# A change to a kernel

A Trainium2 kernel in raw Bass. Each change is traced through the code before it is run; then its result is given, and at the end why.

## The reference

~~~python
import numpy as np
import jax
import jax.numpy as jnp
def _softmax(x, axis=-1):
    return jax.nn.softmax(x, axis=axis)
def _gelu(x):
    return jax.nn.gelu(x, approximate=True)
def _silu(x):
    return jax.nn.silu(x)
def _sigmoid(x):
    return jax.nn.sigmoid(x)
def _layernorm(x, axis=-1, eps=1e-05):
    m = jnp.mean(x, axis=axis, keepdims=True)
    v = jnp.var(x, axis=axis, keepdims=True)
    return (x - m) / jnp.sqrt(v + eps)
def _scatter_add(tgt, idx, src, axis=0):
    return tgt.at[idx].add(src)
def _segment_sum(src, seg, n):
    return jax.ops.segment_sum(src, seg, n)
kernel_name = 'mk_adj_preln_d1_adj_r2_30725a'
def setup_inputs(seed: int=0):
    np.random.seed(seed)
    _w = jnp.asarray
    def _rec_inputs():
        import jax
        import jax.numpy as jnp
        _gk = jax.random.key(seed)
        x = -0.0005207 + 1.001 * jax.random.normal(jax.random.fold_in(_gk, 1), (8192, 128), jnp.float32)
        _a = jax.random.bernoulli(jax.random.fold_in(_gk, 2), 0.00195312, (8192, 8192))
        _a = jnp.logical_or(_a, jnp.swapaxes(_a, -1, -2))
        _a = jnp.logical_or(_a, jnp.eye(8192, dtype=bool))
        _af = _a.astype(jnp.float32)
        _af = _af * jax.random.uniform(jax.random.fold_in(_gk, 3), (8192, 8192), jnp.float32, 0.05, 1)
        adj = _af
        return (x, adj)
    x, adj = _rec_inputs()
    def _L0_gnn_setup():
        import jax, jax.numpy as jnp
        import numpy as np
        ALPHA = 0.1
        N, F = (8192, 128)
        key = jax.random.key(seed)
        k1, k2, k3 = jax.random.split(key, 3)
        x = jax.random.normal(k1, (N, F), dtype=jnp.float32)
        adj = jax.random.uniform(k2, (N, N), dtype=jnp.float32)
        h = jax.random.normal(k3, (N, F), dtype=jnp.float32)
        return {'x': x, 'adj': adj, 'h': h}
    _L0_gnn_all = _L0_gnn_setup()
    _L0_gnn_in = {k: v for k, v in _L0_gnn_all.items() if k in ('h',)}
    del _L0_gnn_all
    return {'x': x, 'adj': adj, 'L0_gnn_h': _L0_gnn_in['h']}
def reference(x, adj, L0_gnn_h):
    import jax
    import jax.numpy as jnp
    def _L0_gnn_ref(x, adj, h):
        import jax, jax.numpy as jnp
        import numpy as np
        ALPHA = 0.1
        N, F = (8192, 128)
        return (1.0 - ALPHA) * (adj @ x) + ALPHA * h
    h = jnp.maximum(_layernorm(x, axis=-1), 0.0)
    x = x + _L0_gnn_ref(h, adj, L0_gnn_h)
    return x
_drawn_inputs = setup_inputs
def setup_inputs(seed=0):
    import zlib
    import numpy as np
    out = dict(_drawn_inputs(seed))
    spreads = {}
    factors = {'L0_gnn_h': 3.787}
    for name, (base, spread) in spreads.items():
        noise = np.random.default_rng([zlib.crc32(name.encode()), seed]).standard_normal(out[name].shape)
        drawn = base * np.exp(spread * noise) if base else spread * noise
        out[name] = jnp.asarray(drawn.astype(out[name].dtype))
    for name, factor in factors.items():
        out[name] = (out[name] * factor).astype(out[name].dtype)
    return out
~~~

## The kernel

This version passes the check below.

~~~python
from contextlib import ExitStack
import concourse.bass as bass
from concourse import mybir
N, F = 8192, 128
P = 128
BLOCKS = N // P
SEG = 512
CHUNKS = N // SEG
QUAD = 4
PIECE = QUAD * SEG
ALPHA = 0.1
EPS = 1e-5
WIDE = 8
QUADS = WIDE // QUAD
WIDE_PIECES = BLOCKS * QUADS
TALL_PIECES = BLOCKS // QUAD
PIECES = WIDE_PIECES + (CHUNKS - WIDE) * TALL_PIECES
RAW_SLOTS, SPLIT_SLOTS = 8, 3
RING = 3
PARTS = {0: 4, 1: 4, 2: 2, 3: 2, 4: 2, 5: 2}
PART_SEMS = sum(PARTS.values())
GROUP_SIZES = [1, 1, 2] + [4] * 15
GROUPS = [(sum(GROUP_SIZES[:g]), sum(GROUP_SIZES[:g + 1])) for g in range(len(GROUP_SIZES))]
GROUP_MAX = max(GROUP_SIZES)
FIRST_STEADY = 4
def steady(g):
    return GROUPS[g][0] * QUADS - 12
LOAD_X = {0: [0, 1], 1: [2], 2: [3]}
for _g in range(FIRST_STEADY, len(GROUPS)):
    LOAD_X.setdefault(steady(_g) - 1, []).append(_g)
FINISH = [(0, WIDE_PIECES), (1, WIDE_PIECES + 3)]
for _j in range(1, CHUNKS - WIDE):
    FINISH.append((WIDE + _j - 1, WIDE_PIECES + TALL_PIECES * _j + 1))
    if _j + 1 < WIDE:
        FINISH.append((_j + 1, WIDE_PIECES + TALL_PIECES * _j + 8))
FINISH.append((CHUNKS - 1, PIECES))
FINISH_AT = {at: n for n, (_, at) in enumerate(FINISH)}
TURN_OF = {c: n for n, (c, _) in enumerate(FINISH)}
WARM_UP = 9
def parts(q):
    n = PARTS.get(q, 1)
    width = PIECE // n
    return [(i, slice(i * width, (i + 1) * width)) for i in range(n)]
def parts_through(q, part=None):
    own = PARTS.get(q, 1) if part is None else part + 1
    return sum(PARTS.get(k, 1) for k in range(q)) + own
def part_of(q, seg):
    return seg * PARTS.get(q, 1) // QUAD
def group_of(block):
    return next(g for g, (a, b) in enumerate(GROUPS) if a <= block < b)
def pieces_of_chunk(c):
    if c < WIDE:
        return WIDE_PIECES - QUADS + c // QUAD + 1
    return WIDE_PIECES + (c - WIDE + 1) * TALL_PIECES
def build(nc, x, adj_wide, adj_tall, res, out):
    fp32, fp32r, bf16 = mybir.dt.float32, mybir.dt.float32r, mybir.dt.bfloat16
    ALU = mybir.AluOpType
    ACT = mybir.ActivationFunctionType
    ctx = ExitStack()
    with ctx:
        def sb(name, shape, dt=fp32):
            return ctx.enter_context(nc.sbuf_tensor(name, shape, dt))
        def sem(name):
            return ctx.enter_context(nc.semaphore(name))
        h_hi = sb("h_hi", [P, BLOCKS, F], fp32r)
        h_lo = sb("h_lo", [P, BLOCKS, F], fp32r)
        raw = sb("raw", [P, RAW_SLOTS, PIECE])
        a_hi = sb("a_hi", [P, SPLIT_SLOTS, PIECE], fp32r)
        a_lo = sb("a_lo", [P, SPLIT_SLOTS, PIECE], fp32r)
        x_sb = sb("x_sb", [P, RING, GROUP_MAX, F])
        h_full = sb("h_full", [P, RING, GROUP_MAX, F])
        res_sb = sb("res_sb", [P, 2, 2, SEG])
        residual = sb("residual", [P, SEG])
        finished = sb("finished", [P, 2, SEG])
        stats = sb("stats", [P, BLOCKS, 6])
        mean_var = sb("mean_var", [P, BLOCKS, 2])
        minus_mean = sb("minus_mean", [P, BLOCKS])
        var_eps = sb("var_eps", [P, BLOCKS])
        exponent = sb("exponent", [P, GROUP_MAX])
        rstd = sb("rstd", [P, BLOCKS])
        shift = sb("shift", [P, BLOCKS])
        warm = sb("warm", [P, SEG], bf16)
        acc = ctx.enter_context(nc.psum_tensor("acc", [P, WIDE, SEG], fp32))
        x_landed = [sem(f"x_landed{g}") for g in range(len(GROUPS))]
        part_landed = [sem(f"part_landed{i}") for i in range(PART_SEMS)]
        raw_landed = [sem(f"raw_landed{s}") for s in range(RAW_SLOTS)]
        res_landed = [sem(f"res_landed{s}") for s in range(2)]
        stored = [sem(f"stored{s}") for s in range(2)]
        warm_ready = sem("warm_ready")
        exponent_ready = sem("exponent_ready")
        stats_ready = sem("stats_ready")
        mean_var_ready = sem("mean_var_ready")
        var_eps_ready = sem("var_eps_ready")
        rstd_ready = sem("rstd_ready")
        scale_ready = sem("scale_ready")
        h_full_ready = sem("h_full_ready")
        h_hi_ready = sem("h_hi_ready")
        h_lo_ready = sem("h_lo_ready")
        first_hi_ready = sem("first_hi_ready")
        hi_ready = sem("hi_ready")
        lo_ready = sem("lo_ready")
        piece_used = sem("piece_used")
        residual_ready = sem("residual_ready")
        finished_ready = sem("finished_ready")
        def landed_turn(q):
            return sum(1 for k in range(q % RAW_SLOTS, q + 1, RAW_SLOTS) if k not in PARTS)
        block = ctx.enter_context(nc.Block())
        def wait_landed(engine, q, i):
            if q in PARTS:
                engine.wait_ge(part_landed[parts_through(q, i) - 1], 16)
            else:
                engine.wait_ge(raw_landed[q % RAW_SLOTS], 16 * landed_turn(q))
        def load_piece(sp, q, i, cols):
            source = (adj_wide[q // QUADS, q % QUADS, :, cols] if q < WIDE_PIECES else
                      adj_tall[(q - WIDE_PIECES) // TALL_PIECES, (q - WIDE_PIECES) % TALL_PIECES, :, cols])
            landed = part_landed[parts_through(q, i) - 1] if q in PARTS else raw_landed[q % RAW_SLOTS]
            sp.dma_start(raw[:, q % RAW_SLOTS, cols], source).then_inc(landed, 16)
        @block.sync
        def _(sp):
            def load_x(g):
                a, b = GROUPS[g]
                if g >= RING:
                    sp.wait_ge(h_full_ready, g - RING + 1)
                sp.dma_start(x_sb[:, g % RING, 0:b - a, :], x[:, a:b, :]).then_inc(x_landed[g], 16)
            def load_residual(n):
                if n >= 2:
                    sp.wait_ge(residual_ready, n - 1)
                sp.dma_start(res_sb[:, n % 2, :, :], res[FINISH[n][0], :, :, :]).then_inc(res_landed[n % 2], 16)
            def store(n):
                sp.wait_ge(finished_ready, n + 1)
                sp.dma_start(out[FINISH[n][0], :, :], finished[:, n % 2, :]).then_inc(stored[n % 2], 16)
            for q in range(PIECES):
                for g in LOAD_X.get(q, []):
                    load_x(g)
                if q >= RAW_SLOTS:
                    sp.wait_ge(lo_ready, parts_through(q - RAW_SLOTS))
                if q:
                    for i, cols in parts(q):
                        load_piece(sp, q, i, cols)
                if q in FINISH_AT:
                    load_residual(FINISH_AT[q])
                if q == PIECES - 8:
                    load_residual(len(FINISH) - 1)
                if q - 9 in FINISH_AT:
                    store(FINISH_AT[q - 9])
            last = len(FINISH) - 1
            sp.wait_ge(finished_ready, last + 1)
            sp.dma_start(out[FINISH[last][0], :, 0:SEG // 2],
                         finished[:, last % 2, 0:SEG // 2]).then_inc(stored[last % 2], 16)
            sp.wait_ge(finished_ready, last + 2)
            sp.dma_start(out[FINISH[last][0], :, SEG // 2:SEG],
                         finished[:, last % 2, SEG // 2:SEG]).then_inc(stored[last % 2], 16)
            sp.wait_ge(stored[(last + 1) % 2], 16 * ((last + 1) // 2))
            sp.wait_ge(stored[last % 2], 16 * (last // 2 + 2))
        @block.gpsimd
        def _(pool):
            nc.gpsimd.memset(warm[:, :], 0.0).then_inc(warm_ready, 1)
            nc.gpsimd.memset(exponent[:, :], -0.5).then_inc(exponent_ready, 1)
            pool.wait_ge(exponent_ready, 1)
            for g, (a, b) in enumerate(GROUPS):
                pool.wait_ge(mean_var_ready, g + 1)
                nc.gpsimd.tensor_scalar(var_eps[:, a:b], mean_var[:, a:b, 1], EPS, None,
                                        ALU.add).then_inc(var_eps_ready, 1)
                nc.gpsimd.tensor_scalar(minus_mean[:, a:b], mean_var[:, a:b, 0], -1.0, None, ALU.mult)
                pool.wait_ge(var_eps_ready, g + 1)
                nc.gpsimd.tensor_tensor(rstd[:, a:b], var_eps[:, a:b], exponent[:, 0:b - a],
                                        ALU.pow).then_inc(rstd_ready, 1)
                pool.wait_ge(rstd_ready, g + 1)
                nc.gpsimd.tensor_tensor(shift[:, a:b], minus_mean[:, a:b], rstd[:, a:b],
                                        ALU.mult).then_inc(scale_ready, 1)
        @block.scalar
        def _(act):
            def normalise(g, first, count):
                a, b = GROUPS[g]
                if first == 0:
                    act.wait_ge(scale_ready, g + 1)
                    if g >= RING:
                        act.wait_ge(h_lo_ready, g - RING + 1)
                for k in range(first, first + count):
                    last = nc.scalar.activation(h_full[:, g % RING, k, :], x_sb[:, g % RING, k, :], ACT.Relu,
                                                bias=shift[:, a + k:a + k + 1], scale=rstd[:, a + k:a + k + 1])
                if first + count == b - a:
                    last.then_inc(h_full_ready, 1)
            def high_h(g):
                a, b = GROUPS[g]
                act.wait_ge(h_full_ready, g + 1)
                nc.scalar.activation(h_hi[:, a:b, :], h_full[:, g % RING, 0:b - a, :],
                                     ACT.Copy).then_inc(h_hi_ready, 1)
            for i, cols in parts(0):
                load_piece(act, 0, i, cols)
            normalise(0, 0, 1)
            high_h(0)
            normalise(1, 0, 1)
            high_h(1)
            for q in range(1, PIECES):
                for i, cols in parts(q):
                    wait_landed(act, q, i)
                    if i == 0 and q >= SPLIT_SLOTS:
                        act.wait_ge(piece_used, q - SPLIT_SLOTS + 1)
                    nc.scalar.activation(a_hi[:, q % SPLIT_SLOTS, cols], raw[:, q % RAW_SLOTS, cols],
                                         ACT.Copy).then_inc(hi_ready, 1)
                if q == 1:
                    normalise(2, 0, 2)
                    high_h(2)
                if q == 5:
                    normalise(3, 0, 2)
                if q == 6:
                    normalise(3, 2, 2)
                    high_h(3)
                for g in range(FIRST_STEADY, len(GROUPS)):
                    if q == steady(g) + 8:
                        normalise(g, 0, 2)
                    if q == steady(g) + 9:
                        normalise(g, 2, 2)
                    if q == steady(g) + 10:
                        high_h(g)
        @block.vector
        def _(dve):
            summed = [0]
            def statistics(g, first, count):
                a, b = GROUPS[g]
                if first == 0:
                    dve.wait_ge(x_landed[g], 16)
                for k in range(first, first + count):
                    last = nc.vector.bn_stats(stats[:, a + k, :], x_sb[:, g % RING, k, :])
                if first + count == b - a:
                    last.then_inc(stats_ready, 1)
            def aggregate(g):
                a, b = GROUPS[g]
                dve.wait_ge(stats_ready, g + 1)
                for k in range(a, b):
                    last = nc.vector.bn_aggr(mean_var[:, k, :], stats[:, k, :])
                last.then_inc(mean_var_ready, 1)
            def low_h(g):
                a, b = GROUPS[g]
                dve.wait_ge(h_hi_ready, g + 1)
                nc.vector.tensor_tensor(h_lo[:, a:b, :], h_full[:, g % RING, 0:b - a, :],
                                        h_hi[:, a:b, :].bitcast(fp32), ALU.subtract).then_inc(h_lo_ready, 1)
            def low_a(q):
                for i, cols in parts(q):
                    if q == 0:
                        dve.wait_ge(first_hi_ready, i + 1)
                    else:
                        dve.wait_ge(hi_ready, parts_through(q, i) - PARTS[0])
                    if i == 0 and q >= SPLIT_SLOTS:
                        dve.wait_ge(piece_used, q - SPLIT_SLOTS + 1)
                    nc.vector.tensor_tensor(a_lo[:, q % SPLIT_SLOTS, cols], raw[:, q % RAW_SLOTS, cols],
                                            a_hi[:, q % SPLIT_SLOTS, cols].bitcast(fp32),
                                            ALU.subtract).then_inc(lo_ready, 1)
            def add_residual(n):
                if n:
                    dve.wait_ge(finished_ready, n)
                dve.wait_ge(res_landed[n % 2], 16 * (n // 2 + 1))
                nc.vector.scalar_tensor_tensor(out=residual[:, :], in0=res_sb[:, n % 2, 1, :], scalar=ALPHA,
                                               in1=res_sb[:, n % 2, 0, :], op0=ALU.mult,
                                               op1=ALU.add).then_inc(residual_ready, 1)
            def finish(n, cols):
                c = FINISH[n][0]
                if cols.start == 0:
                    dve.wait_ge(residual_ready, n + 1)
                    dve.wait_ge(piece_used, pieces_of_chunk(c))
                    if n >= 2:
                        dve.wait_ge(stored[n % 2], 16 * (n // 2))
                nc.vector.scalar_tensor_tensor(out=finished[:, n % 2, cols], in0=acc[:, c % WIDE, cols],
                                               scalar=1.0 - ALPHA, in1=residual[:, cols], op0=ALU.mult,
                                               op1=ALU.add).then_inc(finished_ready, 1)
            statistics(0, 0, 1)
            aggregate(0)
            statistics(1, 0, 1)
            aggregate(1)
            for i, cols in parts(0):
                wait_landed(dve, 0, i)
                nc.vector.tensor_copy(a_hi[:, 0, cols], raw[:, 0, cols]).then_inc(first_hi_ready, 1)
            low_h(0)
            for q in range(PIECES):
                low_a(q)
                if q == 0:
                    low_h(1)
                    statistics(2, 0, 2)
                    aggregate(2)
                if q == 2:
                    low_h(2)
                    statistics(3, 0, 2)
                if q == 3:
                    statistics(3, 2, 2)
                    aggregate(3)
                if q == 7:
                    low_h(3)
                for g in range(FIRST_STEADY, len(GROUPS)):
                    at = steady(g)
                    if at <= q < at + 4:
                        statistics(g, q - at, 1)
                    if q == at + 4:
                        aggregate(g)
                    if q == at + 11:
                        low_h(g)
                if q in FINISH_AT:
                    finish(FINISH_AT[q], slice(0, SEG))
                if q + 2 in FINISH_AT:
                    add_residual(FINISH_AT[q + 2])
            last = len(FINISH) - 1
            finish(last, slice(0, SEG // 2))
            finish(last, slice(SEG // 2, SEG))
        @block.tensor
        def _(pe):
            def wait_hi(q, i):
                if q == 0:
                    pe.wait_ge(first_hi_ready, i + 1)
                else:
                    pe.wait_ge(hi_ready, parts_through(q, i) - PARTS[0])
            pe.wait_ge(warm_ready, 1)
            for _ in range(WARM_UP):
                nc.tensor.matmul(acc[:, WIDE - 1, :], warm[:, 0:P], warm[:, :], start=True, stop=True)
            for q in range(WIDE_PIECES):
                k, quad = q // QUADS, q % QUADS
                slot, g = q % SPLIT_SLOTS, group_of(k)
                if k == GROUPS[g][0] and quad == 0:
                    pe.wait_ge(h_hi_ready, g + 1)
                for j in range(QUAD):
                    cols = slice(j * SEG, (j + 1) * SEG)
                    wait_hi(q, part_of(q, j))
                    nc.tensor.matmul(acc[:, quad * QUAD + j, :], h_hi[:, k, :], a_hi[:, slot, cols],
                                     start=(k == 0), stop=False)
                if k == GROUPS[g][0] and quad == 0:
                    pe.wait_ge(h_lo_ready, g + 1)
                for j in range(QUAD):
                    cols = slice(j * SEG, (j + 1) * SEG)
                    nc.tensor.matmul(acc[:, quad * QUAD + j, :], h_lo[:, k, :], a_hi[:, slot, cols],
                                     start=False, stop=False)
                for j in range(QUAD):
                    cols = slice(j * SEG, (j + 1) * SEG)
                    pe.wait_ge(lo_ready, parts_through(q, part_of(q, j)))
                    last = nc.tensor.matmul(acc[:, quad * QUAD + j, :], h_hi[:, k, :], a_lo[:, slot, cols],
                                            start=False, stop=(k == BLOCKS - 1))
                last.then_inc(piece_used, 1)
            for q in range(WIDE_PIECES, PIECES):
                c, p = WIDE + (q - WIDE_PIECES) // TALL_PIECES, (q - WIDE_PIECES) % TALL_PIECES
                slot, bank = q % SPLIT_SLOTS, acc[:, c % WIDE, :]
                if p == 0:
                    pe.wait_ge(finished_ready, TURN_OF[c % WIDE] + 1)
                wait_hi(q, 0)
                for b in range(QUAD):
                    k, cols = p * QUAD + b, slice(b * SEG, (b + 1) * SEG)
                    nc.tensor.matmul(bank, h_hi[:, k, :], a_hi[:, slot, cols], start=(k == 0), stop=False)
                    nc.tensor.matmul(bank, h_lo[:, k, :], a_hi[:, slot, cols], start=False, stop=False)
                pe.wait_ge(lo_ready, parts_through(q))
                for b in range(QUAD):
                    k, cols = p * QUAD + b, slice(b * SEG, (b + 1) * SEG)
                    last = nc.tensor.matmul(bank, h_hi[:, k, :], a_lo[:, slot, cols], start=False,
                                            stop=(k == BLOCKS - 1))
                last.then_inc(piece_used, 1)
def kernel(x, adj, L0_gnn_h):
    import numpy as np
    import concourse.bacc as bacc
    from concourse.bass_utils import run_bass_kernel_spmd
    x, adj, h0 = np.asarray(x), np.asarray(adj), np.asarray(L0_gnn_h)
    wide = WIDE * SEG
    adj_wide = np.ascontiguousarray(
        adj[:wide].reshape(QUADS, QUAD, SEG, BLOCKS, P).transpose(3, 0, 4, 1, 2)
    ).reshape(BLOCKS, QUADS, P, PIECE)
    adj_tall = np.ascontiguousarray(
        adj[wide:].reshape(CHUNKS - WIDE, SEG, TALL_PIECES, QUAD, P).transpose(0, 2, 4, 3, 1)
    ).reshape(CHUNKS - WIDE, TALL_PIECES, P, PIECE)
    x_t = x.reshape(CHUNKS, SEG, F).transpose(0, 2, 1)
    h0_t = h0.reshape(CHUNKS, SEG, F).transpose(0, 2, 1)
    arrays = {
        "x_dram": np.ascontiguousarray(x.reshape(BLOCKS, P, F).transpose(1, 0, 2)),
        "wide_dram": adj_wide,
        "tall_dram": adj_tall,
        "res_dram": np.ascontiguousarray(np.stack([x_t, h0_t], axis=2)),
    }
    nc = bacc.Bacc("TRN2", target_bir_lowering=False, num_devices=1)
    ins = [nc.dram_tensor(name, a.shape, mybir.dt.from_np(a.dtype), kind="ExternalInput").ap()
           for name, a in arrays.items()]
    out = nc.dram_tensor("out_dram", (CHUNKS, F, SEG), mybir.dt.float32, kind="ExternalOutput").ap()
    build(nc, *ins, out)
    result = run_bass_kernel_spmd(nc, [arrays], core_ids=[0]).results[0]["out_dram"]
    return np.ascontiguousarray(result.reshape(CHUNKS, F, SEG).transpose(0, 2, 1)).reshape(N, F)
~~~

## The check

Each version is built for the chip and then run in the instruction-level simulator with its race detector on. The run must end, and the outputs must be finite and agree with the reference within bounds. A version can fail by a data race, a semaphore race, a deadlock, NaN or inf, wrong values, a read of memory that it has not written, or a refusal by the build. The simulator fills memory that was never written with NaN and refuses most reads of bytes that still belong to an earlier tile.

## Change 1, to the kernel above

~~~diff
--- before.py
+++ after.py
@@ -15,19 +15,31 @@
 WIDE_PIECES = BLOCKS * QUADS
 TALL_PIECES = BLOCKS // QUAD
 PIECES = WIDE_PIECES + (CHUNKS - WIDE) * TALL_PIECES
-RAW_SLOTS, SPLIT_SLOTS = 8, 3
-RING = 3
-PARTS = {0: 4, 1: 4, 2: 2, 3: 2, 4: 2, 5: 2}
+NATIVE = QUADS
+RAW_SLOTS, SPLIT_SLOTS = 6, 3
+PARTS = {0: 4, 1: 4}
+PARTS.update({_q: 2 for _q in range(2, 10)})
 PART_SEMS = sum(PARTS.values())
-GROUP_SIZES = [1, 1, 2] + [4] * 15
-GROUPS = [(sum(GROUP_SIZES[:g]), sum(GROUP_SIZES[:g + 1])) for g in range(len(GROUP_SIZES))]
-GROUP_MAX = max(GROUP_SIZES)
-FIRST_STEADY = 4
-def steady(g):
-    return GROUPS[g][0] * QUADS - 12
-LOAD_X = {0: [0, 1], 1: [2], 2: [3]}
-for _g in range(FIRST_STEADY, len(GROUPS)):
-    LOAD_X.setdefault(steady(_g) - 1, []).append(_g)
+UNIT = 4
+UNITS = BLOCKS // UNIT
+X_RING, H_RING = 6, 4
+GROUPS = [(0, 1), (1, 4), (4, 8), (8, 12), (12, 16)] + [(_b, _b + 8) for _b in range(16, BLOCKS, 8)]
+STATS_AT, AGGREGATE_AT, SHIFT_AT, SCALE_AT, LOW_H_AT, LOAD_X_AT = {}, {}, {}, {}, {}, {}
+for _g, (_a, _b) in enumerate(GROUPS):
+    if _g < 3:
+        continue
+    _single = _b - _a == UNIT
+    _d = 5 if _g == 3 else 2 * _a - 12 if _single else 2 * _a - 19
+    for _k in range(_a, _b):
+        STATS_AT[_d + _k - _a] = _k
+    _end = _d + _b - _a
+    AGGREGATE_AT[_end] = _g
+    SHIFT_AT[_end + 1] = _g
+    for _u in range(_a // UNIT, _b // UNIT):
+        _s = _end + 3 + 2 * (_u - _a // UNIT)
+        SCALE_AT[_s], SCALE_AT[_s + 1] = (_u, 0), (_u, 1)
+        LOW_H_AT[_s + 2] = _u
+        LOAD_X_AT[_d - 1 + 4 * (_u - _a // UNIT)] = _u
 FINISH = [(0, WIDE_PIECES), (1, WIDE_PIECES + 3)]
 for _j in range(1, CHUNKS - WIDE):
     FINISH.append((WIDE + _j - 1, WIDE_PIECES + TALL_PIECES * _j + 1))
@@ -36,18 +48,23 @@
 FINISH.append((CHUNKS - 1, PIECES))
 FINISH_AT = {at: n for n, (_, at) in enumerate(FINISH)}
 TURN_OF = {c: n for n, (c, _) in enumerate(FINISH)}
-WARM_UP = 9
+RES_RING = 8
+RES_LOAD_AT, RES_SUM_AT = {}, {}
+for _n, (_, _at) in enumerate(FINISH):
+    RES_LOAD_AT[12 + 12 * _n if _n < RES_RING else _at - 5] = _n
+    RES_SUM_AT[20 + 12 * _n if _n < RES_RING else _at - 2] = _n
+WARM_UP = 12
 def parts(q):
     n = PARTS.get(q, 1)
     width = PIECE // n
     return [(i, slice(i * width, (i + 1) * width)) for i in range(n)]
-def parts_through(q, part=None):
-    own = PARTS.get(q, 1) if part is None else part + 1
-    return sum(PARTS.get(k, 1) for k in range(q)) + own
+def part_number(q, i):
+    return sum(PARTS.get(k, 1) for k in range(q)) + i
+def split_through(q, i=None):
+    own = PARTS.get(q, 1) if i is None else i + 1
+    return sum(PARTS.get(k, 1) for k in range(NATIVE, q)) + own
 def part_of(q, seg):
     return seg * PARTS.get(q, 1) // QUAD
-def group_of(block):
-    return next(g for g, (a, b) in enumerate(GROUPS) if a <= block < b)
 def pieces_of_chunk(c):
     if c < WIDE:
         return WIDE_PIECES - QUADS + c // QUAD + 1
@@ -67,24 +84,23 @@
         raw = sb("raw", [P, RAW_SLOTS, PIECE])
         a_hi = sb("a_hi", [P, SPLIT_SLOTS, PIECE], fp32r)
         a_lo = sb("a_lo", [P, SPLIT_SLOTS, PIECE], fp32r)
-        x_sb = sb("x_sb", [P, RING, GROUP_MAX, F])
-        h_full = sb("h_full", [P, RING, GROUP_MAX, F])
-        res_sb = sb("res_sb", [P, 2, 2, SEG])
-        residual = sb("residual", [P, SEG])
+        x_sb = sb("x_sb", [P, X_RING * UNIT, F])
+        h_full = sb("h_full", [P, H_RING * UNIT, F])
+        res_sb = sb("res_sb", [P, 2, SEG])
+        residual = sb("residual", [P, RES_RING, SEG])
         finished = sb("finished", [P, 2, SEG])
         stats = sb("stats", [P, BLOCKS, 6])
         mean_var = sb("mean_var", [P, BLOCKS, 2])
-        minus_mean = sb("minus_mean", [P, BLOCKS])
         var_eps = sb("var_eps", [P, BLOCKS])
-        exponent = sb("exponent", [P, GROUP_MAX])
+        exponent = sb("exponent", [P, 2 * UNIT])
         rstd = sb("rstd", [P, BLOCKS])
         shift = sb("shift", [P, BLOCKS])
         warm = sb("warm", [P, SEG], bf16)
         acc = ctx.enter_context(nc.psum_tensor("acc", [P, WIDE, SEG], fp32))
-        x_landed = [sem(f"x_landed{g}") for g in range(len(GROUPS))]
+        x_landed = [sem(f"x_landed{n}") for n in range(UNITS + 1)]
         part_landed = [sem(f"part_landed{i}") for i in range(PART_SEMS)]
         raw_landed = [sem(f"raw_landed{s}") for s in range(RAW_SLOTS)]
-        res_landed = [sem(f"res_landed{s}") for s in range(2)]
+        res_landed = sem("res_landed")
         stored = [sem(f"stored{s}") for s in range(2)]
         warm_ready = sem("warm_ready")
         exponent_ready = sem("exponent_ready")
@@ -92,11 +108,12 @@
         mean_var_ready = sem("mean_var_ready")
         var_eps_ready = sem("var_eps_ready")
         rstd_ready = sem("rstd_ready")
+        positive_ready = sem("positive_ready")
         scale_ready = sem("scale_ready")
+        first_h_ready = sem("first_h_ready")
         h_full_ready = sem("h_full_ready")
         h_hi_ready = sem("h_hi_ready")
         h_lo_ready = sem("h_lo_ready")
-        first_hi_ready = sem("first_hi_ready")
         hi_ready = sem("hi_ready")
         lo_ready = sem("lo_ready")
         piece_used = sem("piece_used")
@@ -104,45 +121,53 @@
         finished_ready = sem("finished_ready")
         def landed_turn(q):
             return sum(1 for k in range(q % RAW_SLOTS, q + 1, RAW_SLOTS) if k not in PARTS)
-        block = ctx.enter_context(nc.Block())
         def wait_landed(engine, q, i):
             if q in PARTS:
-                engine.wait_ge(part_landed[parts_through(q, i) - 1], 16)
+                engine.wait_ge(part_landed[part_number(q, i)], 16)
             else:
                 engine.wait_ge(raw_landed[q % RAW_SLOTS], 16 * landed_turn(q))
-        def load_piece(sp, q, i, cols):
-            source = (adj_wide[q // QUADS, q % QUADS, :, cols] if q < WIDE_PIECES else
-                      adj_tall[(q - WIDE_PIECES) // TALL_PIECES, (q - WIDE_PIECES) % TALL_PIECES, :, cols])
-            landed = part_landed[parts_through(q, i) - 1] if q in PARTS else raw_landed[q % RAW_SLOTS]
-            sp.dma_start(raw[:, q % RAW_SLOTS, cols], source).then_inc(landed, 16)
+        def in_x(k):
+            return k % (X_RING * UNIT)
+        def in_h(k):
+            return k % (H_RING * UNIT)
+        block = ctx.enter_context(nc.Block())
         @block.sync
         def _(sp):
-            def load_x(g):
-                a, b = GROUPS[g]
-                if g >= RING:
-                    sp.wait_ge(h_full_ready, g - RING + 1)
-                sp.dma_start(x_sb[:, g % RING, 0:b - a, :], x[:, a:b, :]).then_inc(x_landed[g], 16)
+            def load_x(n, a, b):
+                if a >= X_RING * UNIT:
+                    sp.wait_ge(h_full_ready, a // UNIT - X_RING + 1)
+                sp.dma_start(x_sb[:, in_x(a):in_x(a) + b - a, :], x[:, a:b, :]).then_inc(x_landed[n], 16)
+            def load_piece(q):
+                if q >= RAW_SLOTS + NATIVE:
+                    sp.wait_ge(lo_ready, split_through(q - RAW_SLOTS))
+                elif q >= RAW_SLOTS:
+                    sp.wait_ge(piece_used, q - RAW_SLOTS + 1)
+                for i, cols in parts(q):
+                    source = (adj_wide[q // QUADS, q % QUADS, :, cols] if q < WIDE_PIECES else
+                              adj_tall[(q - WIDE_PIECES) // TALL_PIECES, (q - WIDE_PIECES) % TALL_PIECES, :, cols])
+                    landed = part_landed[part_number(q, i)] if q in PARTS else raw_landed[q % RAW_SLOTS]
+                    sp.dma_start(raw[:, q % RAW_SLOTS, cols], source).then_inc(landed, 16)
             def load_residual(n):
-                if n >= 2:
-                    sp.wait_ge(residual_ready, n - 1)
-                sp.dma_start(res_sb[:, n % 2, :, :], res[FINISH[n][0], :, :, :]).then_inc(res_landed[n % 2], 16)
+                if n:
+                    sp.wait_ge(residual_ready, n)
+                sp.dma_start(res_sb[:, :, :], res[FINISH[n][0], :, :, :]).then_inc(res_landed, 16)
             def store(n):
                 sp.wait_ge(finished_ready, n + 1)
                 sp.dma_start(out[FINISH[n][0], :, :], finished[:, n % 2, :]).then_inc(stored[n % 2], 16)
-            for q in range(PIECES):
-                for g in LOAD_X.get(q, []):
-                    load_x(g)
-                if q >= RAW_SLOTS:
-                    sp.wait_ge(lo_ready, parts_through(q - RAW_SLOTS))
-                if q:
-                    for i, cols in parts(q):
-                        load_piece(sp, q, i, cols)
-                if q in FINISH_AT:
-                    load_residual(FINISH_AT[q])
-                if q == PIECES - 8:
-                    load_residual(len(FINISH) - 1)
-                if q - 9 in FINISH_AT:
-                    store(FINISH_AT[q - 9])
+            load_x(0, 0, 1)
+            load_piece(0)
+            load_x(1, 1, UNIT)
+            load_piece(1)
+            load_x(2, UNIT, 2 * UNIT)
+            for q in range(NATIVE, PIECES):
+                if q in LOAD_X_AT:
+                    u = LOAD_X_AT[q]
+                    load_x(u + 1, u * UNIT, (u + 1) * UNIT)
+                load_piece(q)
+                if q in RES_LOAD_AT:
+                    load_residual(RES_LOAD_AT[q])
+                if q - RAW_SLOTS - 1 in FINISH_AT:
+                    store(FINISH_AT[q - RAW_SLOTS - 1])
             last = len(FINISH) - 1
             sp.wait_ge(finished_ready, last + 1)
             sp.dma_start(out[FINISH[last][0], :, 0:SEG // 2],
@@ -158,101 +183,90 @@
             nc.gpsimd.memset(exponent[:, :], -0.5).then_inc(exponent_ready, 1)
             pool.wait_ge(exponent_ready, 1)
             for g, (a, b) in enumerate(GROUPS):
-                pool.wait_ge(mean_var_ready, g + 1)
-                nc.gpsimd.tensor_scalar(var_eps[:, a:b], mean_var[:, a:b, 1], EPS, None,
-                                        ALU.add).then_inc(var_eps_ready, 1)
-                nc.gpsimd.tensor_scalar(minus_mean[:, a:b], mean_var[:, a:b, 0], -1.0, None, ALU.mult)
                 pool.wait_ge(var_eps_ready, g + 1)
                 nc.gpsimd.tensor_tensor(rstd[:, a:b], var_eps[:, a:b], exponent[:, 0:b - a],
                                         ALU.pow).then_inc(rstd_ready, 1)
-                pool.wait_ge(rstd_ready, g + 1)
-                nc.gpsimd.tensor_tensor(shift[:, a:b], minus_mean[:, a:b], rstd[:, a:b],
-                                        ALU.mult).then_inc(scale_ready, 1)
         @block.scalar
         def _(act):
-            def normalise(g, first, count):
-                a, b = GROUPS[g]
-                if first == 0:
-                    act.wait_ge(scale_ready, g + 1)
-                    if g >= RING:
-                        act.wait_ge(h_lo_ready, g - RING + 1)
-                for k in range(first, first + count):
-                    last = nc.scalar.activation(h_full[:, g % RING, k, :], x_sb[:, g % RING, k, :], ACT.Relu,
-                                                bias=shift[:, a + k:a + k + 1], scale=rstd[:, a + k:a + k + 1])
-                if first + count == b - a:
+            def scale_h(blocks):
+                for k in blocks:
+                    last = nc.scalar.activation(h_full[:, in_h(k), :], x_sb[:, in_x(k), :], ACT.Relu,
+                                                bias=shift[:, k:k + 1], scale=rstd[:, k:k + 1])
+                return last
+            def high_h(u):
+                act.wait_ge(h_full_ready, u + 1)
+                a, at = u * UNIT, in_h(u * UNIT)
+                nc.scalar.activation(h_hi[:, a:a + UNIT, :], h_full[:, at:at + UNIT, :],
+                                     ACT.Copy).then_inc(h_hi_ready, 1)
+            def scale_unit(u, half):
+                a = u * UNIT + 2 * half
+                if half == 0:
+                    g = next(g for g, (first, end) in enumerate(GROUPS) if first <= a < end)
+                    act.wait_ge(scale_ready, g)
+                    if u >= H_RING:
+                        act.wait_ge(h_lo_ready, u - H_RING + 1)
+                last = scale_h(range(a, a + 2))
+                if half == 1:
                     last.then_inc(h_full_ready, 1)
-            def high_h(g):
-                a, b = GROUPS[g]
-                act.wait_ge(h_full_ready, g + 1)
-                nc.scalar.activation(h_hi[:, a:b, :], h_full[:, g % RING, 0:b - a, :],
-                                     ACT.Copy).then_inc(h_hi_ready, 1)
-            for i, cols in parts(0):
-                load_piece(act, 0, i, cols)
-            normalise(0, 0, 1)
+                    high_h(u)
+            act.wait_ge(scale_ready, 1)
+            scale_h(range(1, UNIT)).then_inc(h_full_ready, 1)
+            act.wait_ge(first_h_ready, 1)
             high_h(0)
-            normalise(1, 0, 1)
-            high_h(1)
-            for q in range(1, PIECES):
+            for q in range(NATIVE, PIECES):
                 for i, cols in parts(q):
                     wait_landed(act, q, i)
-                    if i == 0 and q >= SPLIT_SLOTS:
+                    if i == 0 and q >= NATIVE + SPLIT_SLOTS:
                         act.wait_ge(piece_used, q - SPLIT_SLOTS + 1)
                     nc.scalar.activation(a_hi[:, q % SPLIT_SLOTS, cols], raw[:, q % RAW_SLOTS, cols],
                                          ACT.Copy).then_inc(hi_ready, 1)
-                if q == 1:
-                    normalise(2, 0, 2)
-                    high_h(2)
+                if q == 4:
+                    scale_unit(1, 0)
                 if q == 5:
-                    normalise(3, 0, 2)
-                if q == 6:
-                    normalise(3, 2, 2)
-                    high_h(3)
-                for g in range(FIRST_STEADY, len(GROUPS)):
-                    if q == steady(g) + 8:
-                        normalise(g, 0, 2)
-                    if q == steady(g) + 9:
-                        normalise(g, 2, 2)
-                    if q == steady(g) + 10:
-                        high_h(g)
+                    scale_unit(1, 1)
+                if q in SCALE_AT:
+                    scale_unit(*SCALE_AT[q])
         @block.vector
         def _(dve):
-            summed = [0]
-            def statistics(g, first, count):
-                a, b = GROUPS[g]
-                if first == 0:
-                    dve.wait_ge(x_landed[g], 16)
-                for k in range(first, first + count):
-                    last = nc.vector.bn_stats(stats[:, a + k, :], x_sb[:, g % RING, k, :])
-                if first + count == b - a:
-                    last.then_inc(stats_ready, 1)
+            def statistics(k):
+                return nc.vector.bn_stats(stats[:, k, :], x_sb[:, in_x(k), :])
+            def wait_x(k):
+                if k % UNIT == 0 and k:
+                    dve.wait_ge(x_landed[k // UNIT + 1], 16)
             def aggregate(g):
                 a, b = GROUPS[g]
                 dve.wait_ge(stats_ready, g + 1)
                 for k in range(a, b):
                     last = nc.vector.bn_aggr(mean_var[:, k, :], stats[:, k, :])
                 last.then_inc(mean_var_ready, 1)
-            def low_h(g):
+                dve.wait_ge(mean_var_ready, g + 1)
+                nc.vector.tensor_scalar(var_eps[:, a:b], mean_var[:, a:b, 1], EPS, None,
+                                        ALU.add).then_inc(var_eps_ready, 1)
+            def make_shift(g):
                 a, b = GROUPS[g]
-                dve.wait_ge(h_hi_ready, g + 1)
-                nc.vector.tensor_tensor(h_lo[:, a:b, :], h_full[:, g % RING, 0:b - a, :],
-                                        h_hi[:, a:b, :].bitcast(fp32), ALU.subtract).then_inc(h_lo_ready, 1)
+                dve.wait_ge(rstd_ready, g + 1)
+                nc.vector.scalar_tensor_tensor(out=shift[:, a:b], in0=mean_var[:, a:b, 0], scalar=-1.0,
+                                               in1=rstd[:, a:b], op0=ALU.mult,
+                                               op1=ALU.mult).then_inc(scale_ready, 1)
+            def low_h(u):
+                a, at = u * UNIT, in_h(u * UNIT)
+                dve.wait_ge(h_hi_ready, u + 1)
+                nc.vector.tensor_tensor(h_lo[:, a:a + UNIT, :], h_full[:, at:at + UNIT, :],
+                                        h_hi[:, a:a + UNIT, :].bitcast(fp32), ALU.subtract).then_inc(h_lo_ready, 1)
             def low_a(q):
                 for i, cols in parts(q):
-                    if q == 0:
-                        dve.wait_ge(first_hi_ready, i + 1)
-                    else:
-                        dve.wait_ge(hi_ready, parts_through(q, i) - PARTS[0])
-                    if i == 0 and q >= SPLIT_SLOTS:
+                    dve.wait_ge(hi_ready, split_through(q, i))
+                    if i == 0 and q >= NATIVE + SPLIT_SLOTS:
                         dve.wait_ge(piece_used, q - SPLIT_SLOTS + 1)
                     nc.vector.tensor_tensor(a_lo[:, q % SPLIT_SLOTS, cols], raw[:, q % RAW_SLOTS, cols],
                                             a_hi[:, q % SPLIT_SLOTS, cols].bitcast(fp32),
                                             ALU.subtract).then_inc(lo_ready, 1)
             def add_residual(n):
-                if n:
-                    dve.wait_ge(finished_ready, n)
-                dve.wait_ge(res_landed[n % 2], 16 * (n // 2 + 1))
-                nc.vector.scalar_tensor_tensor(out=residual[:, :], in0=res_sb[:, n % 2, 1, :], scalar=ALPHA,
-                                               in1=res_sb[:, n % 2, 0, :], op0=ALU.mult,
+                dve.wait_ge(res_landed, 16 * (n + 1))
+                if n >= RES_RING:
+                    dve.wait_ge(finished_ready, n - RES_RING + 1)
+                nc.vector.scalar_tensor_tensor(out=residual[:, n % RES_RING, :], in0=res_sb[:, 1, :], scalar=ALPHA,
+                                               in1=res_sb[:, 0, :], op0=ALU.mult,
                                                op1=ALU.add).then_inc(residual_ready, 1)
             def finish(n, cols):
                 c = FINISH[n][0]
@@ -262,74 +276,85 @@
                     if n >= 2:
                         dve.wait_ge(stored[n % 2], 16 * (n // 2))
                 nc.vector.scalar_tensor_tensor(out=finished[:, n % 2, cols], in0=acc[:, c % WIDE, cols],
-                                               scalar=1.0 - ALPHA, in1=residual[:, cols], op0=ALU.mult,
-                                               op1=ALU.add).then_inc(finished_ready, 1)
-            statistics(0, 0, 1)
+                                               scalar=1.0 - ALPHA, in1=residual[:, n % RES_RING, cols],
+                                               op0=ALU.mult, op1=ALU.add).then_inc(finished_ready, 1)
+            dve.wait_ge(x_landed[0], 16)
+            statistics(0).then_inc(stats_ready, 1)
             aggregate(0)
-            statistics(1, 0, 1)
+            nc.vector.tensor_scalar(x_sb[:, 0, :], x_sb[:, 0, :], mean_var[:, 0, 0:1], 0.0, ALU.subtract,
+                                    ALU.max).then_inc(positive_ready, 1)
+            dve.wait_ge(positive_ready, 1)
+            dve.wait_ge(rstd_ready, 1)
+            nc.vector.tensor_scalar(h_full[:, 0, :], x_sb[:, 0, :], rstd[:, 0:1], None,
+                                    ALU.mult).then_inc(first_h_ready, 1)
+            dve.wait_ge(x_landed[1], 16)
+            for k in range(1, UNIT):
+                last = statistics(k)
+            last.then_inc(stats_ready, 1)
             aggregate(1)
-            for i, cols in parts(0):
-                wait_landed(dve, 0, i)
-                nc.vector.tensor_copy(a_hi[:, 0, cols], raw[:, 0, cols]).then_inc(first_hi_ready, 1)
+            make_shift(1)
+            dve.wait_ge(x_landed[2], 16)
+            for k in range(UNIT, 2 * UNIT):
+                last = statistics(k)
+            last.then_inc(stats_ready, 1)
+            aggregate(2)
             low_h(0)
-            for q in range(PIECES):
+            for q in range(NATIVE, PIECES):
                 low_a(q)
-                if q == 0:
+                if q == NATIVE:
+                    make_shift(2)
+                if q == 6:
                     low_h(1)
-                    statistics(2, 0, 2)
-                    aggregate(2)
-                if q == 2:
-                    low_h(2)
-                    statistics(3, 0, 2)
-                if q == 3:
-                    statistics(3, 2, 2)
-                    aggregate(3)
-                if q == 7:
-                    low_h(3)
-                for g in range(FIRST_STEADY, len(GROUPS)):
-                    at = steady(g)
-                    if at <= q < at + 4:
-                        statistics(g, q - at, 1)
-                    if q == at + 4:
-                        aggregate(g)
-                    if q == at + 11:
-                        low_h(g)
+                if q in STATS_AT:
+                    k = STATS_AT[q]
+                    wait_x(k)
+                    last = statistics(k)
+                    if any(k == end - 1 for _, end in GROUPS):
+                        last.then_inc(stats_ready, 1)
+                if q in AGGREGATE_AT:
+                    aggregate(AGGREGATE_AT[q])
+                if q in SHIFT_AT:
+                    make_shift(SHIFT_AT[q])
+                if q in LOW_H_AT:
+                    low_h(LOW_H_AT[q])
                 if q in FINISH_AT:
                     finish(FINISH_AT[q], slice(0, SEG))
-                if q + 2 in FINISH_AT:
-                    add_residual(FINISH_AT[q + 2])
+                if q in RES_SUM_AT:
+                    add_residual(RES_SUM_AT[q])
             last = len(FINISH) - 1
             finish(last, slice(0, SEG // 2))
             finish(last, slice(SEG // 2, SEG))
         @block.tensor
         def _(pe):
-            def wait_hi(q, i):
-                if q == 0:
-                    pe.wait_ge(first_hi_ready, i + 1)
-                else:
-                    pe.wait_ge(hi_ready, parts_through(q, i) - PARTS[0])
             pe.wait_ge(warm_ready, 1)
             for _ in range(WARM_UP):
                 nc.tensor.matmul(acc[:, WIDE - 1, :], warm[:, 0:P], warm[:, :], start=True, stop=True)
-            for q in range(WIDE_PIECES):
-                k, quad = q // QUADS, q % QUADS
-                slot, g = q % SPLIT_SLOTS, group_of(k)
-                if k == GROUPS[g][0] and quad == 0:
-                    pe.wait_ge(h_hi_ready, g + 1)
+            pe.wait_ge(first_h_ready, 1)
+            for q in range(NATIVE):
+                for j in range(QUAD):
+                    wait_landed(pe, q, part_of(q, j))
+                    last = nc.tensor.matmul(acc[:, q * QUAD + j, :], h_full[:, 0, :],
+                                            raw[:, q, j * SEG:(j + 1) * SEG], start=True, stop=False)
+                last.then_inc(piece_used, 1)
+            for q in range(NATIVE, WIDE_PIECES):
+                k, quad, slot = q // QUADS, q % QUADS, q % SPLIT_SLOTS
+                fresh = quad == 0 and (k == 1 or k % UNIT == 0)
+                if fresh:
+                    pe.wait_ge(h_hi_ready, k // UNIT + 1)
                 for j in range(QUAD):
                     cols = slice(j * SEG, (j + 1) * SEG)
-                    wait_hi(q, part_of(q, j))
+                    pe.wait_ge(hi_ready, split_through(q, part_of(q, j)))
                     nc.tensor.matmul(acc[:, quad * QUAD + j, :], h_hi[:, k, :], a_hi[:, slot, cols],
-                                     start=(k == 0), stop=False)
-                if k == GROUPS[g][0] and quad == 0:
-                    pe.wait_ge(h_lo_ready, g + 1)
+                                     start=False, stop=False)
+                if fresh:
+                    pe.wait_ge(h_lo_ready, k // UNIT + 1)
                 for j in range(QUAD):
                     cols = slice(j * SEG, (j + 1) * SEG)
                     nc.tensor.matmul(acc[:, quad * QUAD + j, :], h_lo[:, k, :], a_hi[:, slot, cols],
                                      start=False, stop=False)
                 for j in range(QUAD):
                     cols = slice(j * SEG, (j + 1) * SEG)
-                    pe.wait_ge(lo_ready, parts_through(q, part_of(q, j)))
+                    pe.wait_ge(lo_ready, split_through(q, part_of(q, j)))
                     last = nc.tensor.matmul(acc[:, quad * QUAD + j, :], h_hi[:, k, :], a_lo[:, slot, cols],
                                             start=False, stop=(k == BLOCKS - 1))
                 last.then_inc(piece_used, 1)
@@ -338,12 +363,12 @@
                 slot, bank = q % SPLIT_SLOTS, acc[:, c % WIDE, :]
                 if p == 0:
                     pe.wait_ge(finished_ready, TURN_OF[c % WIDE] + 1)
-                wait_hi(q, 0)
+                pe.wait_ge(hi_ready, split_through(q))
                 for b in range(QUAD):
                     k, cols = p * QUAD + b, slice(b * SEG, (b + 1) * SEG)
                     nc.tensor.matmul(bank, h_hi[:, k, :], a_hi[:, slot, cols], start=(k == 0), stop=False)
                     nc.tensor.matmul(bank, h_lo[:, k, :], a_hi[:, slot, cols], start=False, stop=False)
-                pe.wait_ge(lo_ready, parts_through(q))
+                pe.wait_ge(lo_ready, split_through(q))
                 for b in range(QUAD):
                     k, cols = p * QUAD + b, slice(b * SEG, (b + 1) * SEG)
                     last = nc.tensor.matmul(bank, h_hi[:, k, :], a_lo[:, slot, cols], start=False,
~~~

### Trace

1. Hunks in order.
- Constants: `RAW_SLOTS` goes 8 to 6. `PARTS` now covers pieces 0 to 9. `GROUPS` is rebuilt with mixed sizes. Dictionaries `STATS_AT`, `AGGREGATE_AT`, `SHIFT_AT`, `SCALE_AT`, `LOW_H_AT` and `LOAD_X_AT` replace `steady`.
- Residual schedule: `RES_RING`, `RES_LOAD_AT`, `RES_SUM_AT`. Warm-up goes to 12. `parts_through` becomes `part_number` and `split_through`.
- Buffers: `x_sb` has 24 blocks, `h_full` 16, `res_sb` one slot, `residual` eight. `minus_mean` goes.
- Semaphores: `x_landed` per load, one `res_landed`, new `positive_ready` and `first_h_ready`. `first_hi_ready` goes.
- sync: loads reordered, with new raw-slot waits. gpsimd: only the power remains.
- scalar: works on units of four blocks and skips pieces 0 and 1.
- vector: block 0 normalised here; statistics driven by the dictionaries.
- tensor: pieces 0 and 1 multiply `h_full[:, 0, :]` by `raw` directly into banks 0 to 7.

2. Space, in bytes per partition. `h_hi` and `h_lo` 65536, `raw` 49152, `a_hi` and `a_lo` 49152: 163840. `x_sb` 12288, `h_full` 8192, `res_sb` 4096, `residual` 16384, `finished` 4096: 208896. `stats` 1536, `mean_var` 512, `var_eps`, `rstd` and `shift` 768, `exponent` 32, `warm` 1024: 212768. The Trainium skill gives 224 KiB active less 16 KiB of descriptor scratch, which is 212992. It fits, with few bytes left.

3. Are raw slots reused safely? Piece 6 waits `piece_used >= 1` and piece 7 waits `>= 2`, which cover the tensor engine's reads of slots 0 and 1. Piece 8 waits `lo_ready >= split_through(2)` = 2, both parts of piece 2, and `low_a` follows the scalar read through `hi_ready`. For piece 10, slot 4, `landed_turn` counts only 10, giving 16, which agrees with its first use of `raw_landed[4]`.

4. Split slots start at piece 2: pieces 2, 3 and 4 take slots 2, 0 and 1. Piece 5 reuses slot 2 after `piece_used >= 3`, that is, pieces 0, 1 and 2 done. The native pieces each increment `piece_used`, so the count is right.

5. Block 0. `statistics(0)` follows `x_landed[0]`; `aggregate(0)` waits `mean_var_ready >= 1` before the in-place subtract and max on `x_sb[:, 0, :]` reads its pointer scalar. `positive_ready` and `rstd_ready` gate the write of `h_full[:, 0, :]`. The scalar engine's `high_h(0)` waits for both `first_h_ready` and `h_full_ready`, and so has all four blocks. `shift[:, 0]` is never written, but the only scalar reads begin at block 1 through `scale_h(range(1, UNIT))`.

6. Operands: `h_full` and `raw` are both fp32, each native matmul fills one 2 KiB bank with `start=True`, and later pieces use `start=False` on the same banks. The warm-up left bits set in bank 7, and piece 1's j = 3 clears them with its start.

7. Gate counts early on: `make_shift(1)` and `make_shift(2)` bring `scale_ready` to 1 and 2. `scale_unit(1, 0)` finds g = 2 and waits for 2, and `make_shift(2)` follows `low_a(2)` on the vector queue while scalar reaches piece 4 independently. No cycle forms: `low_a(2)` needs only `hi_ready` of piece 2.

8. Now the dictionaries, run by hand. Group 3 is (8, 12): `_d` = 5, so `STATS_AT[5..8]` = 8..11, aggregate at 9, shift at 10, scale at 12 and 13, low at 14. Group 4 is (12, 16): `_single` is true, `_d` = 2*12 - 12 = 12, so `STATS_AT[12..15]` = 12..15, aggregate at 16. Group 5 is (16, 24): `_single` is false, `_d` = 2*16 - 19 = 13, so `STATS_AT[13..20]` = 16..23, aggregate at 21. Do the two ranges share keys? Yes: 13, 14 and 15. A dictionary keeps the last value, so those keys now hold blocks 16, 17 and 18, and blocks 13, 14 and 15 have no entry.

9. Is there another call for blocks 13 to 15? Outside the loop, `statistics` runs for 0, 1 to 3 and 4 to 7. Inside it runs only through `if q in STATS_AT`. So block 15, the last of group 4, never reaches `if any(k == end - 1 ...)`, and its increment of `stats_ready` does not exist.

10. Count `stats_ready` up to q = 16: block 0 gives 1, block 3 gives 2, block 7 gives 3, block 11 at q = 8 gives 4. At q = 12 block 12 is measured, and at q = 13 to 16 blocks 16 to 19; none ends a group. Then `AGGREGATE_AT[16]` = 4 and `aggregate(4)` runs `dve.wait_ge(stats_ready, g + 1)`, a wait for 5. Could another engine supply the fifth? Only vector instructions increment it. The next is block 23 at q = 20, behind this wait on the same in-order queue.

11. Could the vector engine stop sooner? At q = 13, `wait_x(16)` needs `x_landed[5]`, loaded by unit 4 at sync's q = 12, whose `a` = 16 is below 24 and so has no ring wait. That closes. The residual sum of n = 0 is at 20, after the block. Everything else then stalls: no `low_a(17)`, so the tensor engine stops at piece 17's low part, `piece_used` stays, and scalar and sync fill their slots and wait.

12. Remaining schedule: group 6 has `_d` = 29 and group 5 ends at 20, and later groups are 16 apart with 8 entries, so no other statistics keys collide. For `h_full` row 0, unit 4's scalar write comes after its earlier `piece_used >= 3` waits, which cover the native reads.

13. Weighing: the accesses before q = 16 are ordered by the waits traced, and the space just fits. The lost statistics keys make the vector engine wait for its own later increment on every schedule, so a deadlock is the forecast. The thin space margin is the only rival, as a build refusal.

Verdict before the run: it deadlocks (chance of passing: 2 in 100).

### Result

The version deadlocked.

~~~text
DeadlockException: Deadlock detected!
simulate(): machine quiescent with 54 timeline(s) still parked — deadlock:
  core 0 I-115: parked on SemWait { wait: SyncWait { sync_type: semaphore, id: 163, ant_name: Some("lo_ready"), wait_mode: sem_ge_imm, wait_value: Some(24), wait_reg: None }, receive_overhead_ns: 0 }
  core 0 I-1718: parked on SemWait { wait: SyncWait { sync_type: semaphore, id: 152, ant_name: Some("stats_ready"), wait_mode: sem_ge_imm, wait_value: Some(5), wait_reg: None }, receive_overhead_ns: 7 }
  core 0 I-3056: parked on SemWait { wait: SyncWait { sync_type: semaphore, id: 163, ant_name: Some("lo_ready"), wait_mode: sem_ge_imm, wait_value: Some(24), wait_reg: None }, receive_overhead_ns: 29 }
[cut]
~~~

## Trying a fix

Steps 8 to 10 found it: `stats_ready` parked at 5 is `aggregate(4)`. Both `lo_ready` waits for 24 equal `split_through(17)`, likely sync's piece 23 and the tensor engine's piece 17; the rest is cut. A repair must place group 4's four statistics between groups 3 and 5.

~~~diff
--- before.py
+++ after.py
@@ -30,5 +30,5 @@
         continue
     _single = _b - _a == UNIT
-    _d = 5 if _g == 3 else 2 * _a - 12 if _single else 2 * _a - 19
+    _d = 5 if _g == 3 else 2 * _a - 15 if _single else 2 * _a - 19
     for _k in range(_a, _b):
         STATS_AT[_d + _k - _a] = _k
~~~

Group 4 now measures at 9 to 12, exactly between 5 to 8 and 13 to 20. Its load falls at 8, aggregate at 13, shift at 14, scaling at 16 and 17, low part at 18; none of these keys collides. Block 15 supplies the fifth increment before the wait, and block 12 is needed only at piece 24. Space is unchanged. The remaining risk is a race or wrong value after piece 16, which the deadlock hid. Chance of passing: 90 in 100.

The patched version passed the check.

The patch cures the fault: the group's four statistics calls survive, and `aggregate(4)` gets its increment. The run shows this in the simulator only; the patched version was not run on a chip. The cause's "must place" is too strong: a repair only has to run the calls for blocks 13 to 15 before `aggregate(4)` and keep every other call. No wait is added and no part of the change given up; the printed ranges show no other collision.

## Why change 1 failed

The rule comes from the code: a wait needs an increment that can happen before it, and an assignment to an occupied dictionary key drops the earlier entry together with any increment it carries. Before the change, `if at <= q < at + 4:` was tested for each group from `FIRST_STEADY` on at each piece, so overlap could drop no call. The Trainium skill's page "Debugging Trainium Hangs" lists unsatisfiable semaphore waits as a cause, so a chip would hang too (not run).

The trace in hindsight. The verdict before the first run was right. Step 8 decided it by writing out both key ranges and finding the shared keys; steps 9 and 10 followed this to the missing increment. Step 11's stopping place for the tensor engine fits the printed `lo_ready` wait. The pass of the patched version bears out step 12, that no later group's statistics are lost, and settles the space doubt of step 2 and step 13 as far as the build goes.

To carry over. When a schedule is rewritten as a dictionary keyed by trip number, write out the key ranges of neighbouring groups, above all where the group size or the start formula changes, and check that no entry is overwritten: a lost entry drops its work, and a wait may never end if the entry carried a semaphore increment.
